# A change to a kernel

A Trainium2 kernel in raw Bass. Each change is traced through the code before it is run; then its result is given, and at the end why.

## The inputs

From the reference program:

~~~python
kernel_name = 'mk_prb_d1_jaxref_r8_3d9be5'
~~~

The reference program's inputs, by name, type and shape:

~~~text
L0_attn_x: float32 [16, 256, 128]
L0_attn_Wq: float32 [8, 8]
L0_attn_Wk: float32 [8, 8]
L0_attn_Wv: float32 [8, 8]
L0_ffn_gate_w: float32 [128, 16]
L0_ffn_gate_b: float32 [16]
L0_ffn_w1: float32 [16, 128, 176]
L0_ffn_b1: float32 [16, 176]
L0_ffn_w3: float32 [16, 128, 176]
L0_ffn_b3: float32 [16, 176]
L0_ffn_w2: float32 [16, 176, 128]
L0_ffn_b2: float32 [16, 128]
L0_ffn_sw1: float32 [128, 352]
L0_ffn_sb1: float32 [352]
L0_ffn_sw3: float32 [128, 352]
L0_ffn_sb3: float32 [352]
L0_ffn_sw2: float32 [352, 128]
L0_ffn_sb2: float32 [128]
~~~

## The kernel

This version passes the check below. Parts that the changes do not touch are left out, as marked.

~~~python
import concourse.bass as bass
from concourse import mybir
from contextlib import ExitStack
ALU = mybir.AluOpType
ACT = mybir.ActivationFunctionType
AX = mybir.AxisListType
F32 = mybir.dt.float32
F32R = mybir.dt.float32r
BF16 = mybir.dt.bfloat16
I32 = mybir.dt.int32
U32 = mybir.dt.uint32
P = 128
C, T = 16, 256
N = C * T
NT = N // P
GT = 4
NG = NT // GT
GW = GT * P
QT = 2 * GT
POOLED = (4, 5)
HT = NT // 2
H, D = 16, 8
NE, F = 16, 176
FH = F // 2
FP = 96
SP3 = 112
F2 = 2 * F
SF = 352
SCH = [(0, 128), (128, 128), (256, 96)]
NB = len(SCH)
NS = (2 * N + NE * (P - 1)) // P
UN = 20
FULL = 17
HELD = 4
BEHIND = 6
EHELD = 8
NP = (NS + 1) // 2
UP_BANK = (0, 2)
X_BANK, AT_BANK, DN_BANK = (2, 5, 5, 5, 5, 6), 7, 4
ROW = P + 16
TOK, CWT = P + 1, P + 2
RS = N // P + 1
ND = NS - 2 * N // P
NSL = NE * RS + ND
NZ = NE + ND
PB = 8
PP = P // PB
NZC = (NZ + PB - 1) // PB * PB
CL, NC = 2, NT // 2
YX = 8
DONE = (HT, HT + 8, HT + 12, HT + 14, NT)
LV = len(DONE) + 1
TAIL = tuple((c, 2) for c in range(0, C - 2, 2)) + ((C - 2, 1), (C - 1, 1))
LOOP_ADDS = (0, 1, 2, 3, 4)
TAIL_PE = 5
TAIL_DVE = (6, 7, 8)
ADD_AT = tuple(range(64, 84))
COVER = tuple((2 * t * P + NE * (P - 1)) // P for t in DONE)
FETCH = {67: (0,), 69: (1,), 71: (2,), 73: (3,)}
FINAL = {6: 3, 7: 4, 8: 5}
NW = 11
KEPT = 5
WP = P - 1
EARLY = ((2, 3), (5, 6))
EG = 7
G_BANK = (4, 7)
PACE_UP = {0: 4, 1: 5, 4: 6, 14: 8, 18: 9, 20: 10, 23: 11, 25: 12, 27: 13, 42: 16, 43: 17, 48: 18, 49: 19, 54: 20, 56: 21, 58: 22, 59: 23, 62: 24}
PACE_Y = {12: 1, 17: 2, 22: 3, 28: 4, 29: 5, 34: 6, 35: 7, 37: 8}
PACE_Z = {10: 1, 16: 2, 39: 4, 46: 5, 52: 6}
EPS = 1e-5
BIG = 3.0e38
WQ = NE * F2 // NW
NBIAS = NE * F2
K_ID, K_BLK, K_U, K_ONE = 0, 128, 256, 384
K_REV = 512
K_SLOT = K_REV + NE
K_EOFF = K_SLOT + 1
K_TOK = K_EOFF + NE
K_TOK2 = K_TOK + NT
K_PAD = K_TOK2 + NT
K_RND = K_PAD + NZC
K_STEP = K_RND + LV * NE
K_GW = K_STEP + LV * NE
K_GB = K_GW + NE
K_SB = K_GB + NE
K_HL = K_SB + 2 * NB
KW = K_HL + NE
WARM = 9
NY = 2 * N + NZ * P
class Chain:
    def __init__(self, eng, sem):
        self.eng, self.sem, self.base, self.n = eng, sem, 0, 0
    def did(self, ins):
        ins.then_inc(self.sem, 1)
        self.n += 1
    def sync(self, ins=None):
        if ins is not None:
            self.did(ins)
        self.eng.wait_ge(self.sem, self.base + self.n)
    def turn(self, start, it, per):
        self.base, self.n = start + it * per, 0
    def after(self, total):
        self.base, self.n = 0, total
def build(nc, d):
    ctx = ExitStack()
    with ctx:
        def sb(name, shape, dt=F32):
            return ctx.enter_context(nc.sbuf_tensor(name, shape, dt))
        def sem(name):
            return ctx.enter_context(nc.semaphore(name))
        xslot = nc.dram_tensor("xslot", (NSL * P, ROW), F32).ap()
        ydram = nc.dram_tensor("ydram", (NY, P), F32).ap()
        vdram = nc.dram_tensor("vdram", (1, C * P), F32).ap()
        bdram = nc.dram_tensor("bdram", (2, NBIAS), F32).ap()
        wdram = nc.dram_tensor("wdram", (1, NBIAS), F32).ap()
# ... lines 116 to 118 left out
        X = sb("X", [P, NT, P])
        XR = sb("XR", [P, NT, ROW])
# ... lines 121 to 170 left out
        sS = sb("sS", [P, 2, NB, GW])
# ... lines 172 to 174 left out
        def landing(c, w):
            flat, n = (XR[:].rearrange("p t r -> p (t r)"), c) if c < YX else (xnT, c - YX)
            return flat[:, n * 2 * CL * P:(n + w) * 2 * CL * P].rearrange("p (t k e) -> p t k e", k=2, e=P)
        RX = fw[:, 0:UN * ROW].rearrange("p (u r) -> p u r", r=ROW)
        prod_w = prod[:].rearrange("p b w -> p (b w)")
# ... lines 180 to 184 left out
        PS = ctx.enter_context(nc.psum_tensor("PS", [P, 8, 512], F32))
# ... lines 186 to 188 left out
        def over_e(col):
            return col.rearrange("p (t a) -> p t a", a=1).to_broadcast([P, HT, NE])
        l_x = [sem(f"l_x{g}") for g in range(NG)]
        l_kc, l_ws, l_sw, l_s2, l_w2, l_b = (sem(n) for n in ("l_kc", "l_ws", "l_sw", "l_s2", "l_w2", "l_b"))
        cd, ca, cp = sem("cd"), sem("ca"), sem("cp")
# ... lines 194 to 198 left out
        s_cum, s_tot, s_rk, s_em, s_idx, s_cw, s_pad, s_sl, s_slt = (
            sem(n) for n in ("s_cum", "s_tot", "s_rk", "s_em", "s_idx", "s_cw", "s_pad", "s_sl", "s_slt"))
        s_up, s_sg, s_si, s_sm, s_z, s_zc, s_zt, s_za = (sem(n) for n in ("s_up", "s_sg", "s_si", "s_sm", "s_z", "s_zc", "s_zt", "s_za"))
        s_at, s_ax = sem("s_at"), sem("s_ax")
        k_s1, k_r1 = (sem(n) for n in ("k_s1", "k_r1"))
        d_sc = [[[sem(f"d_sc{k}{h}{q}") for q in range(2)] for h in range(2)] for k in range(2)]
        d_rx = [sem(f"d_rx{u}") for u in range(UN // 2)]
        d_y = [sem(f"d_y{u}") for u in range(UN)]
        r_tp, r_xh, r_xl, r_up, r_sg, r_a, r_at, r_att, r_dn, r_y = (
            sem(n) for n in ("r_tp", "r_xh", "r_xl", "r_up", "r_sg", "r_a", "r_at", "r_att", "r_dn", "r_y"))
        d_yl = [sem(f"d_yl{i}") for i in range(len(TAIL))]
        d_o = sem("d_o")
        r_f, r_fs = sem("r_f"), sem("r_fs")
        s_fin, s_l1, s_l2 = sem("s_fin"), sem("s_l1"), sem("s_l2")
        s_land = sem("s_land")
        s_wh, s_wl = sem("s_wh"), sem("s_wl")
        l_wn, k_wn, d_wn, d_wb, d_wa = (sem(n) for n in ("l_wn", "k_wn", "d_wn", "d_wb", "d_wa"))
        s_f1, s_f2 = sem("s_f1"), sem("s_f2")
        s_alt, k_tok = sem("s_alt"), sem("k_tok")
        x_v = d["x"].rearrange("(c p b) e -> p c (b e)", p=P, b=CL)
        out_v = d["out"].rearrange("(c p b) e -> p c (b e)", p=P, b=CL)
        y_v = ydram[0:2 * N, :].rearrange("(p t k) e -> p t k e", t=NT, k=2)
        xs_v = xslot.rearrange("(s p) r -> s p r", p=P)
        def steps(run, between={}):
            for p in range(-1, NP + 2):
                if p in between:
                    between[p]()
                run(p)
        def has(p):
            return 0 <= p < NP
        def width(p):
            return min(2, NS - 2 * p)
        def ups(p, lo, hi):
            return PS[:, UP_BANK[p % 2]:UP_BANK[p % 2] + width(p), lo:hi]
        def x_bank(p):
            return PS[:, X_BANK[p if p < 4 else 4 + p % 2], 0:width(p) * P]
        def z_bank(g):
            return 5 if g < 2 else 4 if g < NG - 1 else 6
        block = ctx.enter_context(nc.Block(no_gpsimd_drain=True))
        @block.sync
        def _(sp):
            def load_x(g):
                sp.dma_start(X[:, g * GT:(g + 1) * GT, :].rearrange("p (c b) e -> p c (b e)", b=CL),
                             x_v[:, g * GT // CL:(g + 1) * GT // CL, :]).then_inc(l_x[g], 16)
            for g in range(2):
                load_x(g)
            sp.dma_start(wneg[:], d["w13"][WP:P, :].rearrange("a (p w) -> (a p) w", p=P)).then_inc(l_wn, 16)
            load_x(2)
            sp.dma_start(kc[:], d["kc"]).then_inc(l_kc, 16)
            load_x(3)
            sp.dma_start(sw13[:], d["sw13"]).then_inc(l_sw, 16)
            for g in range(4, NG):
                load_x(g)
            sp.dma_start(wbd[:].rearrange("p a b -> p (a b)"), d["wqk"]).then_inc(l_ws, 16)
            sp.dma_start(sw2[:, 0:2, :], d["sw2"][0:256, :].rearrange("(c p) n -> p c n", p=P)).then_inc(l_s2, 16)
            sp.dma_start(sw2[0:SP3, 2, :], d["sw2"][256:256 + SP3, :]).then_inc(l_s2, 16)
            sp.dma_start(braw[:], d["biases"]).then_inc(l_b, 16)
            sp.wait_ge(k_wn, 1)
            sp.dma_start(wdram.rearrange("a (p w) -> (a p) w", p=P), wneg[:]).then_inc(d_wn, 16)
            sp.wait_ge(k_fz, 2)
            fz_v = fz.rearrange("p (c w) -> p c w", w=PB * ROW)
            for q in range(NE, NZ, PB):
                n = min(PB, NZ - q)
                sp.dma_start(xs_v[NE * RS + q - NE:NE * RS + q - NE + n].rearrange("s (p b) r -> (s p) (b r)", b=PB),
                             fz_v[0:n * PP, q // PB, :]).then_inc(d_fill, 16)
            sp.wait_ge(d_wn, 16)
            sp.dma_start(w13, wdram.to_broadcast([P, NBIAS])).then_inc(d_wb, 16)
            sp.wait_ge(k_bl, 1)
            for k, part in enumerate((bhi, blo)):
                sp.dma_start(bdram[k].rearrange("(p w) -> p w", p=P), part[:].bitcast(F32)).then_inc(d_bst, 16)
            sp.wait_ge(s_vs, 1)
# ... lines 270 to 288 left out
            def scattered(h):
                for k in range(2):
                    for q in range(2):
                        sp.wait_ge(d_sc[k][h][q], 16 * QT)
            held = [sp.alloc_register(f"slot{v}") for v in range(HELD)]
            def load(j, u, used):
                if j % HELD == 0:
                    n = min(HELD, NS - j)
                    sp.reg_load(held[0:n], emi[1:2, j:j + n])
                if used is not None:
                    sp.wait_ge(d_y[u], 16 * used)
                sl = sp.snap(held[j % HELD], min_val=0, max_val=NSL - 1)
                sp.dma_start(RX[:, u, :], xs_v[bass.ds(sl, 1)].rearrange("s p r -> p (s r)")).then_inc(d_rx[u // 2], 16)
# ... lines 302 to 310 left out
            def fetch(i):
                c, w = TAIL[i]
                sp.dma_start(landing(c, w), y_v[:, c * CL:(c + w) * CL, :, :]).then_inc(d_yl[i], 16)
# ... lines 314 to 324 left out
            def store_added(i):
                c, w = TAIL[i]
                sp.wait_ge(s_l2, 2 * LOOP_ADDS.index(i) + 2)
                sp.dma_start(out_v[:, c:c + w, :],
                             X[:, c * CL:(c + w) * CL, :].rearrange("p (c b) e -> p c (b e)", b=CL)).then_inc(d_o, 16)
# ... lines 330 to 345 left out
        def _(pool):
            ch = Chain(pool, cp)
            def landed(j):
                pool.wait_ge(d_y[j % UN], 16 * (j // UN + 1))
                pool.sem_inc(s_land, 1)
# ... lines 351 to 363 left out
                             kc[:, K_PAD:K_PAD + NZC].bitcast(I32).rearrange("p (s a) -> p s a", a=1)).then_inc(k_fz, 1)
            ch.did(pool.tensor_copy(XR[:, :, TOK:TOK + 1].bitcast(I32),
                                    kc[:, K_TOK:K_TOK + NT].bitcast(I32).rearrange("p (s a) -> p s a", a=1)))
            pool.tensor_copy(alt[:, :, 0:1].bitcast(I32),
                             kc[:, K_TOK2:K_TOK2 + NT].bitcast(I32).rearrange("p (s a) -> p s a", a=1)).then_inc(k_tok, 1)
            pool.wait_ge(l_ws, 16)
            pool.tensor_tensor(wbd[:], wbd[:], kc[:, K_BLK:K_BLK + P].rearrange("p (a b) -> p a b", a=1)
                               .to_broadcast([P, 3, P]), ALU.mult).then_inc(k_wbd, 1)
            for g in POOLED:
                pool.wait_ge(s_rs, g // 2 + 1)
                for t in range(g * GT, (g + 1) * GT):
                    ins = pool.tensor_scalar(XR[:, t, 0:P], X[:, t, :], mv[:, t, 0:1], rstd[:, t:t + 1],
                                             ALU.subtract, ALU.mult)
                ins.then_inc(s_xp, 1)
            pool.wait_ge(d_wb, 16)
            pool.dma_start(w13, d["w13"], accum_op=ALU.add, max_dma_last_dim=NBIAS).then_inc(d_wa, 16)
            ch.sync()
            n = 0
            for h in range(2):
                for k in range(2):
                    pool.wait_ge(s_idx, 2 * h + k + 1)
                    pool.wait_ge(s_cw, 2 * h + k + 1)
                    for q in range(2):
                        part = slice(h * HT + q * QT, h * HT + (q + 1) * QT)
                        if k == 1:
                            pool.wait_ge(s_alt, 2 * (2 * h + q) + 2)
                        for t in range(part.start, part.stop):
                            if n in PACE_UP:
                                pool.wait_ge(s_up, PACE_UP[n])
                            if n in PACE_Y:
                                pool.wait_ge(s_y, PACE_Y[n])
                            if n in PACE_Z:
                                pool.wait_ge(s_z, PACE_Z[n])
                            pool.indirect_dma_start(xslot, bass.IndirectOffsetOnAxis(ap=idx[:, k, t:t + 1], axis=0),
                                                    XR[:, t, :], None).then_inc(d_sc[k][h][q], 16)
                            n += 1
            for p in range(NP):
                pool.wait_ge(r_y, p + 1)
                for j in range(2 * p, 2 * p + width(p)):
                    v = j % UN
                    if j >= BEHIND:
                        landed(j - BEHIND)
                    pool.indirect_dma_start(ydram, bass.IndirectOffsetOnAxis(ap=RX[:, v, TOK:TOK + 1].bitcast(I32), axis=0),
                                            yb[:, v, :], None).then_inc(d_y[v], 16)
            for j in range(NS - BEHIND, NS):
                landed(j)
        @block.vector
        def _(dve):
            ch = Chain(dve, cd)
            def stats(g):
                dve.wait_ge(l_x[g], 16)
                for t in range(g * GT, (g + 1) * GT):
                    ins = dve.bn_stats(st[:, t, :], X[:, t, :])
                ch.sync(ins)
                for t in range(g * GT, (g + 1) * GT):
                    ins = dve.bn_aggr(mv[:, t, :], st[:, t, :])
                ins.then_inc(s_var, 1)
            def invert(q):
                dve.wait_ge(s_std, q + 1)
                v = rstd[:, q * QT:(q + 1) * QT]
                dve.reciprocal(v, v).then_inc(s_rs, 1)
            def norm(g):
                dve.wait_ge(s_rs, g // 2 + 1)
                for t in range(g * GT, (g + 1) * GT):
                    ins = dve.tensor_scalar(XR[:, t, 0:P], X[:, t, :], mv[:, t, 0:1], rstd[:, t:t + 1],
                                            ALU.subtract, ALU.mult)
                ins.then_inc(s_xn, 1)
            def half(h):
                return slice(h * HT, (h + 1) * HT)
            def flat(v, h):
                return v[:, half(h)].rearrange("p t e -> p (t e)")
            def first(h):
                v = half(h)
                at = PS[:, G_BANK[h], 0:HT * NE].rearrange("p (t e) -> p t e", e=NE)
                dve.wait_ge(s_gl, (h + 1) * NG // 2)
                ch.sync(dve.tensor_reduce(sm[:, MX, v], at, AX.X, ALU.max))
                dve.tensor_tensor(lg[:, v], at, over_e(sm[:, MX, v]), ALU.subtract).then_inc(s_dl, 1)
# ... lines 441 to 447 left out
            def second(h):
                v = half(h)
                dve.tensor_reduce(sm[:, MX2, v], lg2[:, v], AX.X, ALU.max).then_inc(s_m2, 1)
                dve.wait_ge(s_m2, h + 1)
                ch.sync(dve.tensor_tensor(eq[:, v], lg2[:, v], over_e(sm[:, MX2, v]), ALU.is_equal))
                ch.sync(dve.tensor_tensor(eq[:, v], eq[:, v], rev_b, ALU.mult))
            def third(h):
                v = half(h)
                ch.sync(dve.tensor_reduce(sm[:, R2, v], eq[:, v], AX.X, ALU.max))
                ch.sync(dve.tensor_tensor(m2[:, v], over_e(sm[:, R2, v]), rev_b, ALU.is_equal))
                ch.sync(dve.tensor_tensor(mbf[:, h], m1[:, v].rearrange("p t e -> p e t"),
                                          m2[:, v].rearrange("p t e -> p e t"), ALU.add))
            def weigh(h):
                v = half(h)
                dve.wait_ge(s_exg, 2 * h + 2)
                ch.sync(dve.tensor_reduce(sm[:, SUM, v], ex[:, v], AX.X, ALU.add))
                dve.reciprocal(XR[:, v, CWT:CWT + 1], sm[:, SUM, v].rearrange("p (t a) -> p t a", a=1)).then_inc(s_cw, 1)
                dve.wait_ge(s_cw, 2 * h + 1)
                dve.tensor_tensor(alt[:, v, 1:2], sm[:, CW2, v].rearrange("p (t a) -> p t a", a=1),
                                  XR[:, v, CWT:CWT + 1], ALU.mult).then_inc(s_cw, 1)
            def rank(h):
                dve.wait_ge(k_keep, 1)
                dve.tensor_tensor_scan(cum[:, h].rearrange("p e t -> p (e t)"), keep.rearrange("p e t -> p (e t)"),
                                       mbf[:, h].rearrange("p e t -> p (e t)"), 0.0, ALU.mult, ALU.add).then_inc(s_cum, 1)
            def index(k, h):
                v = half(h)
                m, r = ((m1, R1), (m2, R2))[k]
                dve.wait_ge(s_rk, h + 1)
                if k:
                    dve.wait_ge(s_idx, 2 * h + k)
                ch.sync(dve.tensor_tensor(eq[:, v], PS[:, 4, h * HT * NE:(h + 1) * HT * NE].rearrange("p (e t) -> p t e", e=NE),
                                          m[:, v], ALU.mult))
                dve.tensor_reduce(idx[:, k, v], eq[:, v], AX.X, ALU.max).then_inc(s_idx, 1)
# ... lines 481 to 509 left out
            dve.tensor_tensor(blo[:], braw[:], bhi[:].bitcast(F32), ALU.subtract).then_inc(k_bl, 1)
            def slot_table():
                level, ends, left = (se[:, k, :] for k in range(3))
                lv, lf, size = (v.rearrange("p (k e) -> p k e", e=NE) for v in (level, left, sz[:]))
                slot_no = kc[0:NS, K_SLOT:K_SLOT + 1]
                dve.wait_ge(s_tot, 1)
                dve.tensor_tensor(padr[:], PS[0:1, 4, (LV - 1) * NE:LV * NE], kc[0:1, K_EOFF:K_EOFF + NE], ALU.add).then_inc(s_pad, 1)
                ch.sync(dve.tensor_tensor(ntl[:], PS[:, 4, 0:LV * NE], kc[:, K_RND:K_RND + LV * NE], ALU.add))
                ch.sync(dve.tensor_scalar(ntl[:], ntl[:], 7, None, ALU.arith_shift_right))
                ch.sync(dve.tensor_copy(level, ntl[:]))
                ch.did(dve.tensor_copy(size[:, 0, :], lv[:, 0, :]))
                ch.did(dve.tensor_tensor(size[:, 1:LV, :], lv[:, 1:LV, :], lv[:, 0:LV - 1, :], ALU.subtract))
                ch.sync(dve.tensor_scalar(left, level, -1.0, float(RS), ALU.mult, ALU.add))
                ch.did(dve.tensor_tensor(lf[:, 1:LV, 0:NE - 1], lf[:, 1:LV, 0:NE - 1], lv[:, 0:LV - 1, 1:NE], ALU.add))
                ch.did(dve.scalar_tensor_tensor(out=lf[:, 0:LV - 1, NE - 1], in0=lv[:, 0:LV - 1, 0], scalar=-float(NE * RS),
                                                in1=lf[:, 0:LV - 1, NE - 1], op0=ALU.add, op1=ALU.add))
                ch.sync(dve.tensor_tensor_scan(ends, kc[:, K_ONE:K_ONE + LV * NE], sz[:], 0.0, ALU.mult, ALU.add))
                ch.sync(dve.tensor_tensor(ge[:, 2, :], slot_no.to_broadcast([NS, LV * NE]), ends[0:NS], ALU.is_ge))
                ch.did(dve.tensor_tensor(ge[:, 0, :], ge[:, 2, :], kc[0:NS, K_STEP:K_STEP + LV * NE], ALU.mult))
                ch.sync(dve.tensor_tensor(ge[:, 1, :], ge[:, 2, :], left[0:NS], ALU.mult))
                ch.sync(dve.tensor_reduce(slf[:], ge[:, 0:2, :], AX.X, ALU.add))
                ch.sync(dve.tensor_scalar(slf[:, 0:1], slf[:, 0:1], float(NE - 1), float(F2), ALU.min, ALU.mult))
                dve.tensor_tensor(slf[:, 1:2], slf[:, 1:2], slot_no, ALU.add).then_inc(s_sl, 1)
            def final_waits():
                reach = se[0:1, 1, :].rearrange("p (k e) -> p k e", e=NE)[:, LV - len(FINAL):LV, NE - 1:NE]
                dve.tensor_scalar(fin[:].rearrange("p (k j) -> p k j", j=1), reach, 1.0, None, ALU.max).then_inc(s_fin, 1)
            def second_place(h, q):
                v = slice(h * HT + q * QT, h * HT + (q + 1) * QT)
                dve.wait_ge(k_tok, 1)
                dve.wait_ge(d_sc[0][h][q], 16 * QT)
                dve.tensor_copy(XR[:, v, TOK:TOK + 1].bitcast(I32), alt[:, v, 0:1].bitcast(I32)).then_inc(s_alt, 1)
                dve.wait_ge(s_cw, 2 * h + 2)
                dve.tensor_copy(XR[:, v, CWT:CWT + 1], alt[:, v, 1:2]).then_inc(s_alt, 1)
            def slots():
                dve.wait_ge(s_slt, 1)
                dve.tensor_copy(emi[:], PS[0:2, 4, LV * NE:LV * NE + NS]).then_inc(s_em, 1)
            def gated(g, b):
                for c, (_, m) in enumerate(SCH):
                    dve.wait_ge(s_si, g * NB + c + 1)
                    for w in (slice(0, GW // 2), slice(GW // 2, GW)):
                        ins = dve.tensor_tensor(sS[0:m, b, c, w], sS[0:m, b, c, w], sG[0:m, b, c, w], ALU.mult)
                    ins.then_inc(s_sm, 1)
            def gated_up(g, c):
                m, k, b = SCH[c][1], (c + g) % 2, g % 2
                dve.wait_ge(s_sg, g * NB + c + 2 * NB + 1)
                dve.scalar_tensor_tensor(out=sS[0:m, b, c, :], in0=PS[0:m, 2 + k, :], scalar=sbc[0:m, c, 1:2],
                                         in1=sS[0:m, b, c, :], op0=ALU.add, op1=ALU.mult).then_inc(s_sm, 1)
            def add_z(g):
                dve.wait_ge(s_zt, g + 1)
                v = X[:, g * GT:(g + 1) * GT, :].rearrange("p t e -> p (t e)")
                dve.tensor_tensor(v, PS[:, z_bank(g), :], v, ALU.add).then_inc(s_za, 1)
            def attend_product(g, k):
                c = g * 2 + k
                prv = pr[:, c, :].rearrange("p (b h) -> p b h", b=2).rearrange(
                    "p b (h a) -> p b h a", a=1).to_broadcast([P, 2, H, D])
                vbv = Vb[:, c:c + 1, :].rearrange("p a (h e) -> p a h e", h=H).to_broadcast([P, 2, H, D])
                return dve.tensor_tensor(ap[:, k, :].rearrange("p (b h e) -> p b h e", b=2, h=H), prv, vbv, ALU.mult)
            def attend_part(n):
                c = n // 2
                if n % 2 == 0:
                    if c >= 2:
                        dve.wait_ge(s_ax, c - 1)
                    attend_product(c // 2, c % 2).then_inc(s_at, 1)
                else:
                    dve.wait_ge(s_at, c + 1)
                    dve.wait_ge(s_za, c // 2 + 1)
                    v = X[:, c * CL:(c + 1) * CL, :].rearrange("p t e -> p (t e)")
                    dve.tensor_tensor(v, ap[:, c % 2, :], v, ALU.add).then_inc(s_ax, 1)
            def score(g):
                dve.wait_ge(s_y, g + 1)
                if g >= 2:
                    ch.sync()
                dve.tensor_tensor(prod[:, g % 2, :].rearrange("p (t e) -> p t e", t=GT),
                                  PS[:, 6 + g % 2, :].rearrange("p (t e) -> p t e", t=GT),
                                  XR[:, g * GT:(g + 1) * GT, 0:P], ALU.mult).then_inc(s_pr, 1)
            def tally(g):
                dve.wait_ge(s_pr, g + 1)
                ch.did(dve.tensor_reduce(sc[:, g * GT * H:(g + 1) * GT * H],
                                         prod[:, g % 2, :].rearrange("p (r d) -> p r d", d=D), AX.X, ALU.add))
            def split(q):
                dve.wait_ge(s_wh, q + 1)
                for at in (q * WQ, q * WQ + WQ // 2):
                    cols = slice(at, at + WQ // 2)
                    ins = dve.tensor_tensor(w13l[0:WP, cols], w13[0:WP, cols], w13h[0:WP, cols].bitcast(F32), ALU.subtract)
                ins.then_inc(s_wl, 1)
            def shift_scores():
                ch.sync()
                sc_v = sc[:].rearrange("p (c r) -> p c r", c=C)
                ch.sync(dve.tensor_reduce(mxa[:], sc_v.rearrange("p c r -> p r c"), AX.X, ALU.max))
                dve.tensor_tensor(sd[:], sc_v, mxa[:].rearrange("p (a r) -> p a r", a=1).to_broadcast([P, C, 2 * H]),
                                  ALU.subtract).then_inc(s_ds, 1)
            def shares():
                dve.wait_ge(s_exa, 1)
                ch.sync(dve.tensor_reduce(mxa[:], pr.rearrange("p c r -> p r c"), AX.X, ALU.add))
                ch.sync(dve.reciprocal(mxa[:], mxa[:]))
                ch.sync(dve.tensor_tensor(pr, pr,
                                          mxa[:].rearrange("p (a r) -> p a r", a=1).to_broadcast([P, C, 2 * H]), ALU.mult))
                dve.wait_ge(d_vb, 16)
            gated(0, 0)
            first(1)
            second(1)
            gated(1, 1)
            add_z(0)
            weigh(1)
            gated_up(2, 0)
            third(1)
            gated_up(2, 1)
            rank(1)
            add_z(1)
            score(0)
            second_place(0, 0)
            index(0, 1)
            index(1, 1)
            tally(0)
            gated_up(2, 2)
            split(0)
            gated_up(3, 0)
            score(1)
            tally(1)
            gated_up(3, 1)
            split(1)
            score(2)
            slot_table()
            second_place(0, 1)
            gated_up(3, 2)
            split(2)
            score(3)
            slots()
            final_waits()
            tally(2)
            score(4)
            tally(3)
            tally(4)
            split(3)
            add_z(2)
            gated_up(4, 0)
            gated_up(4, 1)
            score(5)
            score(6)
            tally(5)
            gated_up(4, 2)
            tally(6)
            score(7)
            tally(7)
            shift_scores()
            split(4)
            add_z(3)
            shares()
            gated_up(5, 0)
            gated_up(5, 1)
            split(5)
            add_z(4)
            gated_up(5, 2)
            split(6)
            gated_up(6, 0)
            split(7)
            gated_up(6, 1)
            second_place(1, 0)
            gated_up(6, 2)
            split(8)
            add_z(5)
            gated_up(7, 0)
            gated_up(7, 1)
            split(9)
            gated_up(7, 2)
            split(10)
            dve.wait_ge(s_wl, NW)
            def low(p):
                q, w = 2 * (p % 2), width(p)
                dve.wait_ge(r_xh, p + 1)
                dve.tensor_tensor(rxl[:, q:q + w, :].rearrange("p b e -> p (b e)"), x_bank(p),
                                  rxh[:, q:q + w, :].rearrange("p b e -> p (b e)").bitcast(F32), ALU.subtract).then_inc(r_xl, 1)
            def run(p):
                if has(p):
                    q, w = 2 * (p % 2), width(p)
                    dve.wait_ge(r_sg, p + 1)
                    dve.tensor_tensor(ra[:, q:q + w, :], sg[:, q:q + w, :], ups(p, F, F2), ALU.mult).then_inc(r_a, 1)
                if has(p + 2):
                    low(p + 2)
                if has(p - 2):
                    w, v = width(p - 2), 2 * (p - 2) % UN
                    dve.wait_ge(r_dn, p - 1)
                    dve.tensor_tensor(yb[:, v:v + w, :], PS[:, DN_BANK, 0:w * P].rearrange("p (b e) -> p b e", e=P),
                                      RX[:, v:v + w, CWT:CWT + 1].to_broadcast([P, w, P]), ALU.mult).then_inc(r_y, 1)
            def dense_six():
                add_z(6)
            def add_rows(n):
                i, b, k = LOOP_ADDS[n // 4], n // 2 % 2, n % 2
                c, w = TAIL[i]
                o = X[:, (c + b) * CL:(c + b + 1) * CL, :]
                rows = landing(c, w)[:, b * CL:(b + 1) * CL, k, :]
                if k:
                    dve.wait_ge(s_l1, n // 2 + 1)
                else:
                    dve.wait_ge(d_yl[i], 16)
                dve.tensor_tensor(o, rows, o, ALU.add).then_inc(s_l2 if k else s_l1, 1)
            low(0)
            for p in range(-1, NP + 2):
                if p == 0:
                    dve.wait_ge(s_z, NG - 1)
                if p == 1:
                    second_place(1, 1)
                    dense_six()
                    dve.wait_ge(s_z, NG)
                    dve.memset(turned[64:96], 1.0).then_inc(k_r1, 1)
                if p == 2:
                    add_z(7)
                run(p)
                if 2 <= p < 2 + C:
                    attend_part(2 * p - 4)
                    attend_part(2 * p - 3)
                for n, at in enumerate(ADD_AT):
                    if at // 2 == p:
                        add_rows(n)
            for n, i in enumerate(TAIL_DVE):
                c, w = TAIL[i]
                o = X[:, c * CL:(c + w) * CL, :]
                dve.wait_ge(d_yl[i], 16)
                dve.tensor_tensor(o, landing(c, w)[:, :, 0, :], o, ALU.add).then_inc(s_f1, 1)
                dve.wait_ge(s_f1, n + 1)
                dve.tensor_tensor(o, o, landing(c, w)[:, :, 1, :], ALU.add).then_inc(s_f2, 1)
        @block.scalar
        def _(act):
            def early(n):
                g, c = n // NB, n % NB
                m = SCH[c][1]
                act.wait_ge(s_up, n + 1)
                act.activation(sS[0:m, g, c, :], PS[0:m, EARLY[n % 2][0], :], ACT.Identity, bias=sbc[0:m, c, 0:1]).then_inc(s_sg, 1)
                act.activation(sG[0:m, g, c, :], PS[0:m, EARLY[n % 2][1], :], ACT.Identity, bias=sbc[0:m, c, 1:2]).then_inc(s_sg, 1)
            def silus(g):
                for c, (_, m) in enumerate(SCH):
                    act.wait_ge(s_sg, 2 * (g * NB + c) + 2)
                    act.activation(sS[0:m, g, c, :], sS[0:m, g, c, :], ACT.Silu).then_inc(s_si, 1)
            def shifted_exp(h):
                act.wait_ge(s_dl, h + 1)
                v = slice(h * HT, (h + 1) * HT)
                act.activation(ex[:, v, :].rearrange("p t e -> p (t e)"), lg[:, v, :].rearrange("p t e -> p (t e)"), ACT.Exp).then_inc(s_exg, 1)
            def deviation(q):
                act.wait_ge(s_var, 2 * q + 2)
                act.activation(rstd[:, q * QT:(q + 1) * QT], mv[:, q * QT:(q + 1) * QT, 1], ACT.Sqrt,
                               bias=eps[:, 0:1]).then_inc(s_std, 1)
            def copies(g):
                act.wait_ge(s_tp, g + 1)
                for k in range(2):
                    act.activation(xnT[:, g * GW + k * T:g * GW + (k + 1) * T], PS[:, g % 2, k * T:(k + 1) * T],
                                   ACT.Copy, accum_out=xsum[:, 2 * g + k:2 * g + k + 1]).then_inc(s_xt, 1)
            def second_exp(h):
                act.wait_ge(s_m2, h + 1)
                act.activation(sm[:, CW2, h * HT:(h + 1) * HT], sm[:, MX2, h * HT:(h + 1) * HT], ACT.Exp).then_inc(s_exg, 1)
            def gates(g, c):
                m, b = SCH[c][1], g % 2
                k = (c + g) % 2
                act.wait_ge(s_up, g * NB + c + 1)
                act.activation(sS[0:m, b, c, :], PS[0:m, k, :], ACT.Silu, bias=sbc[0:m, c, 0:1]).then_inc(s_sg, 1)
            def z_copy(g):
                act.wait_ge(s_z, g + 1)
                act.activation(zT[:, g % 2, :], PS[:, z_bank(g), :], ACT.Copy).then_inc(s_zc, 1)
            def high(q):
                if q == 0:
                    act.wait_ge(d_wa, 16)
                cols = slice(q * WQ, (q + 1) * WQ)
                act.activation(w13h[0:WP, cols], w13[0:WP, cols], ACT.Copy).then_inc(s_wh, 1)
# ... lines 772 to 780 left out
            copies(3)
            deviation(2)
            early(1)
            deviation(3)
            shifted_exp(0)
            early(2)
            early(3)
            second_exp(0)
            copies(4)
            early(4)
            copies(5)
            act.wait_ge(l_b, 16)
            act.activation(bhi[:], braw[:], ACT.Copy).then_inc(k_bh, 1)
            silus(0)
            copies(6)
            copies(7)
            early(5)
            act.wait_ge(k_mbd, 1)
            act.activation(mbd[:], PS[:, 0, 0:P], ACT.Copy).then_inc(k_mbd, 1)
            act.wait_ge(s_v, 1)
            act.activation(vS[:], PS[0:C, 1, 0:P], ACT.Copy).then_inc(s_vs, 1)
            silus(1)
            shifted_exp(1)
            second_exp(1)
            z_copy(0)
            gates(2, 0)
            gates(2, 1)
            z_copy(1)
            gates(2, 2)
            gates(3, 0)
            high(0)
            gates(3, 1)
            high(1)
            gates(3, 2)
            high(2)
            high(3)
            z_copy(2)
            gates(4, 0)
            gates(4, 1)
            gates(4, 2)
            high(4)
            act.wait_ge(s_ds, 1)
            act.activation(pr.rearrange("p c r -> p (c r)"), sd[:].rearrange("p c r -> p (c r)"), ACT.Exp,
                           scale=float(P) ** -0.5).then_inc(s_exa, 1)
            z_copy(3)
            gates(5, 0)
            gates(5, 1)
            high(5)
            z_copy(4)
            gates(5, 2)
            gates(6, 0)
            high(6)
            high(7)
            z_copy(5)
            gates(6, 1)
            gates(6, 2)
            high(8)
            gates(7, 0)
            gates(7, 1)
            high(9)
            gates(7, 2)
            high(10)
            def upper(p):
                q, w = 2 * (p % 2), width(p)
                act.wait_ge(r_tp, p + 1)
                act.activation(rxh[:, q:q + w, :].rearrange("p b e -> p (b e)"), x_bank(p), ACT.Copy).then_inc(r_xh, 1)
            def run(p):
                if has(p):
                    q, w = 2 * (p % 2), width(p)
                    act.wait_ge(r_up, p + 1)
                    act.activation(sg[:, q:q + w, :], ups(p, 0, F), ACT.Silu).then_inc(r_sg, 1)
                if has(p + 2):
                    upper(p + 2)
                if has(p - 1):
                    b, w = (p - 1) % 2, width(p - 1)
                    act.wait_ge(r_at, p)
                    if p == 1:
                        act.wait_ge(k_r1, 1)
                    act.activation(raT[0:FH, b, 0:2 * w * P], PS[0:FH, AT_BANK, 0:2 * w * P], ACT.Copy).then_inc(r_att, 1)
            upper(0)
            steps(run, {0: lambda: z_copy(6), 1: lambda: z_copy(7)})
            c, w = TAIL[TAIL_PE]
            act.wait_ge(r_f, 1)
            act.activation(X[:, c * CL:(c + w) * CL, :].rearrange("p t e -> p (t e)"), PS[:, 0, :], ACT.Copy).then_inc(r_fs, 1)
            act.wait_ge(r_fs, 1)
            act.dma_start(out_v[:, c:c + w, :],
                          X[:, c * CL:(c + w) * CL, :].rearrange("p (c b) e -> p c (b e)", b=CL)).then_inc(d_o, 16)
            c, w = TAIL[TAIL_DVE[0]]
            act.wait_ge(s_f2, 1)
            act.dma_start(out_v[:, c:c + w, :],
                          X[:, c * CL:(c + w) * CL, :].rearrange("p (c b) e -> p c (b e)", b=CL)).then_inc(d_o, 16)
        @block.tensor
        def _(pe):
            def turn(g):
                if g in POOLED:
                    pe.wait_ge(s_xp, POOLED.index(g) + 1)
                else:
                    pe.wait_ge(s_xn, g + 1 - sum(o < g for o in POOLED))
                if g >= 2:
                    pe.wait_ge(s_xt, 2 * g - 2)
                for t in range(GT):
                    ins = pe.transpose(PS[:, g % 2, t * P:(t + 1) * P], XR[:, g * GT + t, 0:P], ident)
                ins.then_inc(s_tp, 1)
            def bias(h):
                pe.matmul(PS[:, G_BANK[h], 0:HT * NE].rearrange("p (t e) -> p t e", e=NE), kc[0:1, K_ONE:K_ONE + P],
                          gb.rearrange("p (a e) -> p a e", a=1).to_broadcast([1, HT, NE]), start=True, stop=False)
            def logits(g):
                pe.wait_ge(s_xt, 2 * g + 2)
                for t in range(g * GT, (g + 1) * GT):
                    k = t % HT
                    ins = pe.matmul(PS[:, G_BANK[t // HT], k * NE:(k + 1) * NE], xnT[:, t * P:(t + 1) * P], gw, start=False, stop=(k == HT - 1))
                ins.then_inc(s_gl, 1)
            def rank(h):
                at = PS[:, 4, h * HT * NE:(h + 1) * HT * NE].rearrange("p (e t) -> p e t", e=NE)
                pe.wait_ge(k_bf, 1)
                pe.wait_ge(s_cum, h + 1)
                pe.matmul(at, lbf[:], mbf[:, h], start=True, stop=False)
                pe.matmul(at, obf[0:2, :], eob[:].rearrange("p (e a) -> p e a", a=1).to_broadcast([2, NE, HT]), start=False, stop=False)
                if h:
                    pe.matmul(at, obf[:], cum[:, 0, :, HT - 1:HT].to_broadcast([P, NE, HT]), start=False, stop=False)
                pe.matmul(at, obf[:], cum[:, h], start=False, stop=True).then_inc(s_rk, 1)
            def project(g):
                if g >= 2:
                    pe.wait_ge(s_pr, g - 1)
                for t in range(GT):
                    tile = g * GT + t
                    ins = pe.matmul(PS[:, 6 + g % 2, t * P:(t + 1) * P], xnT[:, tile * P:(tile + 1) * P], mbd[:],
                                    start=True, stop=True)
                ins.then_inc(s_y, 1)
            def up(g, c):
                f, m = SCH[c]
                k = (c + g) % 2
                if g == 2 and c < 2:
                    pe.wait_ge(s_sg, 4 * NB - 2)
                else:
                    pe.wait_ge(s_sm, g * NB + c - 1)
                xv = xnT[:, g * GW:(g + 1) * GW]
                pe.matmul(PS[0:m, k, :], sw1[:, f:f + m], xv, start=True, stop=True)
                pe.matmul(PS[0:m, 2 + k, :], sw3[:, f:f + m], xv, start=True, stop=True).then_inc(s_up, 1)
            def early(n):
                f, m = SCH[n % NB]
                if n >= 2:
                    pe.wait_ge(s_sg, 2 * n - 2)
                xv = xnT[:, (n // NB) * GW:(n // NB + 1) * GW]
                pe.matmul(PS[0:m, EARLY[n % 2][0], :], sw1[:, f:f + m], xv, start=True, stop=True)
                pe.matmul(PS[0:m, EARLY[n % 2][1], :], sw3[:, f:f + m], xv, start=True, stop=True).then_inc(s_up, 1)
            def down(g):
                b = g % 2
                pe.wait_ge(s_sm, g * NB + NB)
                if g == 2:
                    pe.wait_ge(s_em, 1)
                elif g and g < NG - 1:
                    pe.wait_ge(s_za, g)
                for c, (_, m) in enumerate(SCH):
                    k = m + (c == NB - 1)
                    ins = pe.matmul(PS[:, z_bank(g), :], sw2[0:k, c, :], sS[0:k, b, c, :], start=(c == 0), stop=(c == NB - 1))
                ins.then_inc(s_z, 1)
            def back(g):
                pe.wait_ge(s_zc, g + 1)
                for t in range(GT):
                    ins = pe.transpose(PS[:, z_bank(g), t * P:(t + 1) * P], zT[:, g % 2, t * P:(t + 1) * P], ident)
                ins.then_inc(s_zt, 1)
            pe.wait_ge(k_warm, 2)
            for _ in range(WARM):
                pe.matmul(PS[:, 3, 0:2 * P], prod[:, 0, 0:P], prod[:, 0, 0:2 * P], start=True, stop=True)
            pe.wait_ge(l_kc, 16)
            turn(0)
            bias(0)
            turn(1)
            logits(0)
            logits(1)
            pe.wait_ge(l_sw, 16)
            early(0)
            turn(2)
            turn(3)
            early(1)
            logits(2)
            logits(3)
            early(2)
            early(3)
            turn(4)
            early(4)
            bias(1)
            logits(4)
            turn(5)
            rank(0)
            early(5)
            logits(5)
            turn(6)
            turn(7)
            logits(6)
            logits(7)
            pe.wait_ge(k_wbd, 1)
            pe.wait_ge(s_xt, 2 * NG)
            pe.matmul(PS[:, 0, 0:P], wbd[:, 0, :], wbd[:, 1, :], start=True, stop=True).then_inc(k_mbd, 1)
            pe.matmul(PS[0:C, 1, 0:P], xsum[:], wbd[:, 2, :], start=True, stop=True).then_inc(s_v, 1)
            pe.wait_ge(s_sg, 4 * NB)
            pe.wait_ge(k_s1, 1)
            pe.wait_ge(l_s2, 32)
            down(0)
            pe.wait_ge(k_mbd, 2)
            up(2, 0)
            back(0)
            project(0)
            pe.wait_ge(s_vs, 1)
            up(2, 1)
            down(1)
            pe.wait_ge(s_dl, 2)
            project(1)
            up(2, 2)
            back(1)
            rank(1)
            up(3, 0)
            pe.wait_ge(s_idx, 4)
            for k in range(LV):
                at = PS[:, 4, k * NE:(k + 1) * NE]
                ins = pe.matmul(at, obf[:], cum[:, 0, :, HT - 1], start=True, stop=(k < 2))
                if k >= 2:
                    ins = pe.matmul(at, obf[:], cum[:, 1, :, DONE[k - 1] - HT - 1], start=False, stop=True)
            ins.then_inc(s_tot, 1)
            project(2)
            up(3, 1)
            up(3, 2)
            up(4, 0)
            project(3)
            pe.wait_ge(s_sl, 1)
            pe.matmul(PS[0:2, 4, LV * NE:LV * NE + NS], slf[:], ident[0:NS, 0:NS], start=True, stop=True).then_inc(s_slt, 1)
            project(4)
            up(4, 1)
            down(2)
            project(5)
            project(6)
            back(2)
            up(4, 2)
            project(7)
            down(3)
            up(5, 0)
            back(3)
            up(5, 1)
            down(4)
            up(5, 2)
            back(4)
            up(6, 0)
            down(5)
            up(6, 1)
            back(5)
            up(6, 2)
            up(7, 0)
            up(7, 1)
            up(7, 2)
            pe.wait_ge(s_sm, NG * NB - 1)
            held = [pe.alloc_register(f"expert{v}") for v in range(EHELD)]
            def read_experts(p):
                v, n = 2 * p % EHELD, min(4, NS - 2 * p)
                pe.reg_load(held[v:v + n], emi[0:1, 2 * p:2 * p + n])
            value = {}
            def expert(j):
                value[j] = pe.snap(held[j % EHELD], min_val=0, max_val=(NE - 1) * F2)
                return value[j]
            def turn_rows(p):
                if 2 <= p <= 4:
                    pe.wait_ge(r_xl, p)
                v = 2 * p
                pe.wait_ge(d_rx[v % UN // 2], 32 * (v // UN) + 16 * width(p))
                for i in range(width(p)):
                    j = v + i
                    ins = pe.transpose(x_bank(p)[:, i * P:(i + 1) * P], RX[:, j % UN, 1:P + 1], ident)
                ins.then_inc(r_tp, 1)
            def run(p):
                if has(p):
                    q = 2 * (p % 2)
                    if p == 0:
                        pe.wait_ge(s_wl, NW)
                        pe.wait_ge(s_sm, NG * NB)
                        pe.wait_ge(d_bup, 32)
                        pe.wait_ge(l_w2, 16)
# ... lines 1057 to 1067 left out
                if has(p - 1):
                    q = 2 * ((p - 1) % 2)
                    pe.wait_ge(r_a, p)
                    if p == 1:
                        pe.wait_ge(s_pr, NG)
                    else:
                        pe.wait_ge(r_att, p - 1)
                    for i in range(width(p - 1)):
# ... lines 1076 to 1079 left out
                if has(p - 2):
# ... lines 1081 to 1083 left out
                    if p == 2:
                        pe.wait_ge(s_za, NG)
                    if p > 2:
                        pe.wait_ge(r_y, p - 2)
# ... lines 1088 to 1095 left out
            def last_two():
                down(7)
                back(6)
            turn_rows(0)
            steps(run, {0: lambda: down(6), 1: last_two, 2: lambda: back(7)})
            pe.wait_ge(r_a, NP)
            c, w = TAIL[TAIL_PE]
# ... lines 1103 to 1107 left out
def constants():
# ... lines 1109 to 1127 left out
    k[:, K_STEP + NE - 1:K_STEP + (LV - 1) * NE:NE] = 1 - NE
    return k
def arrays_of(inp):
    import numpy as np
# ... lines 1132 to 1148 left out
    r = {
        "x": a["L0_attn_x"].reshape(N, P),
        "kc": kc,
        "wqk": np.concatenate([np.tile(a["L0_attn_Wq"], (H, H)), np.tile(a["L0_attn_Wk"], (H, H)),
                               np.tile(a["L0_attn_Wv"].T, (H, H))], axis=1),
# ... lines 1154 to 1157 left out
    }
    return {n: np.ascontiguousarray(v) for n, v in r.items()}
def program(nc, arrays):
    d = {n: nc.dram_tensor(f"in_{n}", v.shape, mybir.dt.from_np(v.dtype), kind="ExternalInput").ap()
         for n, v in arrays.items()}
    d["out"] = nc.dram_tensor("out_0", (N, P), F32, kind="ExternalOutput").ap()
    build(nc, d)
def kernel(**inputs):
    import concourse.bacc as bacc
    from concourse.bass_utils import run_bass_kernel_spmd
    arrays = arrays_of(inputs)
    nc = bacc.Bacc("TRN2", target_bir_lowering=False, num_devices=1)
    program(nc, arrays)
    r = run_bass_kernel_spmd(nc, [{f"in_{n}": v for n, v in arrays.items()}], core_ids=[0])
    return r.results[0]["out_0"].reshape(C, T, P)
~~~

## The check

Each version is built for the chip and then run in the instruction-level simulator with its race detector on. The run must end, and the outputs must be finite and agree with the reference within bounds. A version can fail by a data race, a semaphore race, a deadlock, NaN or inf, wrong values, a read of memory that it has not written, or a refusal by the build. The simulator fills memory that was never written with NaN and refuses most reads of bytes that still belong to an earlier tile.

## Change 1, to the kernel above

~~~diff
--- before.py
+++ after.py
@@ -64,9 +64,10 @@
 EARLY = ((2, 3), (5, 6))
 EG = 7
 G_BANK = (4, 7)
-PACE_UP = {0: 4, 1: 5, 4: 6, 14: 8, 18: 9, 20: 10, 23: 11, 25: 12, 27: 13, 42: 16, 43: 17, 48: 18, 49: 19, 54: 20, 56: 21, 58: 22, 59: 23, 62: 24}
-PACE_Y = {12: 1, 17: 2, 22: 3, 28: 4, 29: 5, 34: 6, 35: 7, 37: 8}
-PACE_Z = {10: 1, 16: 2, 39: 4, 46: 5, 52: 6}
+PACE_UP = {0: 5, 2: 6, 14: 8, 18: 9, 21: 10, 22: 11, 26: 12, 27: 13, 31: 14, 34: 15, 38: 16, 42: 17, 44: 18, 45: 19, 49: 20, 51: 21, 52: 22, 54: 23, 55: 24}
+PACE_Y = {13: 1, 17: 2, 20: 3, 28: 4, 29: 5, 35: 6, 36: 7, 38: 8}
+PACE_Z = {11: 1, 16: 2, 24: 3, 33: 4, 41: 5, 48: 6}
+PACE_T = {12: 1, 19: 2, 26: 3, 35: 4, 43: 5, 49: 6}
 EPS = 1e-5
 BIG = 3.0e38
 WQ = NE * F2 // NW
@@ -233,7 +234,7 @@
         def x_bank(p):
             return PS[:, X_BANK[p if p < 4 else 4 + p % 2], 0:width(p) * P]
         def z_bank(g):
-            return 5 if g < 2 else 4 if g < NG - 1 else 6
+            return 5 if g < 3 else 4 if g < NG - 1 else 6
         block = ctx.enter_context(nc.Block(no_gpsimd_drain=True))
         @block.sync
         def _(sp):
@@ -394,6 +395,8 @@
                                 pool.wait_ge(s_y, PACE_Y[n])
                             if n in PACE_Z:
                                 pool.wait_ge(s_z, PACE_Z[n])
+                            if n in PACE_T:
+                                pool.wait_ge(s_zt, PACE_T[n])
                             pool.indirect_dma_start(xslot, bass.IndirectOffsetOnAxis(ap=idx[:, k, t:t + 1], axis=0),
                                                     XR[:, t, :], None).then_inc(d_sc[k][h][q], 16)
                             n += 1
@@ -615,64 +618,65 @@
             third(1)
             gated_up(2, 1)
             rank(1)
+            second_place(0, 0)
             add_z(1)
             score(0)
-            second_place(0, 0)
             index(0, 1)
             index(1, 1)
+            gated_up(2, 2)
+            gated_up(3, 0)
+            second_place(0, 1)
+            slot_table()
+            final_waits()
+            gated_up(3, 1)
             tally(0)
-            gated_up(2, 2)
-            split(0)
-            gated_up(3, 0)
             score(1)
             tally(1)
-            gated_up(3, 1)
-            split(1)
             score(2)
-            slot_table()
-            second_place(0, 1)
             gated_up(3, 2)
-            split(2)
+            add_z(2)
+            tally(2)
+            split(0)
+            slots()
             score(3)
-            slots()
-            final_waits()
-            tally(2)
+            gated_up(4, 0)
             score(4)
             tally(3)
+            split(1)
+            gated_up(4, 1)
             tally(4)
+            split(2)
             split(3)
-            add_z(2)
-            gated_up(4, 0)
-            gated_up(4, 1)
+            gated_up(4, 2)
+            add_z(3)
             score(5)
+            tally(5)
+            split(4)
             score(6)
-            tally(5)
-            gated_up(4, 2)
+            gated_up(5, 0)
             tally(6)
             score(7)
             tally(7)
             shift_scores()
-            split(4)
-            add_z(3)
+            gated_up(5, 1)
+            add_z(4)
+            second_place(1, 0)
+            gated_up(5, 2)
+            split(5)
+            split(6)
             shares()
-            gated_up(5, 0)
-            gated_up(5, 1)
-            split(5)
-            add_z(4)
-            gated_up(5, 2)
-            split(6)
             gated_up(6, 0)
+            gated_up(6, 1)
             split(7)
-            gated_up(6, 1)
-            second_place(1, 0)
+            second_place(1, 1)
+            add_z(5)
             gated_up(6, 2)
             split(8)
-            add_z(5)
             gated_up(7, 0)
+            split(9)
             gated_up(7, 1)
-            split(9)
+            split(10)
             gated_up(7, 2)
-            split(10)
             dve.wait_ge(s_wl, NW)
             def low(p):
                 q, w = 2 * (p % 2), width(p)
@@ -708,7 +712,6 @@
                 if p == 0:
                     dve.wait_ge(s_z, NG - 1)
                 if p == 1:
-                    second_place(1, 1)
                     dense_six()
                     dve.wait_ge(s_z, NG)
                     dve.memset(turned[64:96], 1.0).then_inc(k_r1, 1)
@@ -811,35 +814,35 @@
             high(0)
             gates(3, 1)
             high(1)
+            z_copy(2)
+            high(2)
             gates(3, 2)
-            high(2)
             high(3)
-            z_copy(2)
             gates(4, 0)
+            high(4)
             gates(4, 1)
+            z_copy(3)
             gates(4, 2)
-            high(4)
+            high(5)
+            gates(5, 0)
+            high(6)
+            z_copy(4)
+            gates(5, 1)
+            gates(5, 2)
             act.wait_ge(s_ds, 1)
             act.activation(pr.rearrange("p c r -> p (c r)"), sd[:].rearrange("p c r -> p (c r)"), ACT.Exp,
                            scale=float(P) ** -0.5).then_inc(s_exa, 1)
-            z_copy(3)
-            gates(5, 0)
-            gates(5, 1)
-            high(5)
-            z_copy(4)
-            gates(5, 2)
             gates(6, 0)
-            high(6)
+            z_copy(5)
             high(7)
-            z_copy(5)
             gates(6, 1)
             gates(6, 2)
             high(8)
             gates(7, 0)
+            high(9)
             gates(7, 1)
-            high(9)
+            high(10)
             gates(7, 2)
-            high(10)
             def upper(p):
                 q, w = 2 * (p % 2), width(p)
                 act.wait_ge(r_tp, p + 1)
@@ -927,7 +930,7 @@
             def down(g):
                 b = g % 2
                 pe.wait_ge(s_sm, g * NB + NB)
-                if g == 2:
+                if g == 3:
                     pe.wait_ge(s_em, 1)
                 elif g and g < NG - 1:
                     pe.wait_ge(s_za, g)
@@ -991,6 +994,7 @@
             back(1)
             rank(1)
             up(3, 0)
+            project(2)
             pe.wait_ge(s_idx, 4)
             for k in range(LV):
                 at = PS[:, 4, k * NE:(k + 1) * NE]
@@ -998,28 +1002,27 @@
                 if k >= 2:
                     ins = pe.matmul(at, obf[:], cum[:, 1, :, DONE[k - 1] - HT - 1], start=False, stop=True)
             ins.then_inc(s_tot, 1)
-            project(2)
             up(3, 1)
+            down(2)
             up(3, 2)
+            back(2)
             up(4, 0)
             project(3)
             pe.wait_ge(s_sl, 1)
             pe.matmul(PS[0:2, 4, LV * NE:LV * NE + NS], slf[:], ident[0:NS, 0:NS], start=True, stop=True).then_inc(s_slt, 1)
             project(4)
             up(4, 1)
-            down(2)
+            down(3)
+            up(4, 2)
+            back(3)
             project(5)
             project(6)
-            back(2)
-            up(4, 2)
+            up(5, 0)
             project(7)
-            down(3)
-            up(5, 0)
-            back(3)
+            down(4)
             up(5, 1)
-            down(4)
+            back(4)
             up(5, 2)
-            back(4)
             up(6, 0)
             down(5)
             up(6, 1)
~~~

### Trace

1. Hunks in order.
 - `PACE_UP/Y/Z` get new values and `PACE_T` is new. These are Pool waits on `s_up`, `s_y`, `s_z`, `s_zt`.
 - `z_bank(2)` goes from bank 4 to bank 5.
 - Pool gains `wait_ge(s_zt, PACE_T[n])`.
 - DVE order: `second_place`, `slot_table`, `final_waits`, `add_z`, `score`, `tally`, `split`, `gated_up`, `shares` are permuted. They touch XR, `prod`, X, w13l, sS and banks 2-7.
 - `second_place(1,1)` leaves the p==1 slot of the loop.
 - ACT order: `z_copy`, `high`, `gates` and the exp are permuted.
 - `down`: the `s_em` wait moves from g=2 to g=3.
 - PE order: `project(2)`, `down(2..4)`, `back(2..4)` are permuted.

2. Bank 5 with the new `z_bank(2)`. The earlier users are `early` (banks 5, 6) and z 0 and 1. `down(2)` now takes the branch `pe.wait_ge(s_za, g)`, so s_za >= 2, and `add_z(1)`, the last bank 5 reader, has completed. `z_copy(2)` waits s_z >= 3, `back(2)` waits s_zc >= 3, `add_z(2)` waits s_zt >= 3. The next bank 5 writer is `turn_rows(1)`. Before it PE passed `down(4)` with s_za >= 4, beyond `add_z(2)` at 3. Ordered.

3. Bank 4. Is `down(3)` allowed to overwrite it without `s_za` >= 3? The bank holds the totals (columns 0-95) and the slot transpose (columns 96-174, NS = 79). `slots()` reads the latter and raises `s_em`. `ntl`'s read is chained to `s_sl`, then `s_slt`, then `slots`. `down(3)` waits `s_em` >= 1. The z 2 data is in bank 5, so nothing about `add_z(2)` matters here. `down(4)` waits s_za >= 4, `down(5)` 5, `down(6)` 6. Closed by `if g == 3`.

4. sS double buffer. `gates(g, c)` writes `sS[b]` that `down(g-2)` reads, and waits only `s_up`. The protection is `z_copy(g-2)`, earlier on ACT, through s_z. New ACT order: `z_copy(2)` precedes `gates(4,0)`, `z_copy(3)` stands after `gates(4,1)` and before `gates(5,0)`, `z_copy(4)` precedes `gates(6,0)`, `z_copy(5)` precedes `gates(7,0)`. All four hold.

5. zT double buffer. `z_copy(2)` writes zT[0], read by `back(0)`. PE issues `back(0)` before `down(2)`, and the Trainium skill's TensorE page states that matmuls complete in program order, so s_z >= 3 covers it. Likewise `back(1)` precedes `down(3)`, `back(2)` precedes `down(4)`, `back(3)` precedes `down(5)`.

6. `prod` and banks 6, 7. `score(g)` overwrites prod[g%2], read by `tally(g-2)`. `score` has `ch.sync()` for g >= 2, which covers any tally already issued. Order: t0, s1, t1, s2, t2, s3, s4, t3, t4, s5, t5, s6, t6, s7, t7. `score(4)` follows t2, `score(5)` follows t3, `score(6)` follows t4, `score(7)` follows t5. `project(g)` waits s_pr >= g-1, so the bank is read first.

7. Does `slot_table` between `score(0)` and `tally(0)` hurt `prod[0]`, if a temporary lies inside `prod`? The tensor lines are left out. In the earlier order it ran with score(2) untallied, also prod[0] live and prod[1] free, and `score(3)` wrote prod[1] before `slots`. The new order has the same live half, so no printed line creates a new overlap. `final_waits` now precedes `slots`. It reads `se[0:1, 1]`, last written in a `ch.sync` op.

8. Scatter side. n runs 0-7 (h0 k0 q0), 8-15 (q1), 16-31 (k1), 32-47 (h1 k0), 48-63 (h1 k1). `second_place(0,0)` needs n <= 7: pace s_up 5 and 6, both `early` matmuls, independent of later DVE work. `second_place(0,1)` needs n <= 15: s_z 1, s_zt 1, s_y 1, s_up 8 (`up(2,1)`), all issued by PE before `up(3,0)`. Its 8 DMAs need the full 128 on `d_sc[0][0][1]`, so the overwrite of TOK and CWT is safe.

9. `second_place(1,0)` needs n <= 39: s_up 16 (`up(5,0)`), s_y 8, s_z 4, s_zt 4. DVE has passed `gated_up(5,1)` (s_up 17), `score(7)` and `add_z(4)` (s_zt 5). `second_place(1,1)` needs n <= 47: s_up 19, s_z 5, s_zt 5. DVE has passed `gated_up(6,1)` (s_up 20) and `add_z(4)`. The s_alt counts 2, 4, 6, 8 keep the order Pool expects in `2 * (2 * h + q) + 2`. n 48-55 need s_up <= 24, s_z 6, s_zt 6, all before the row loop. No cycle.

10. Walk of the three queues, first part. PE: `up(3,0)`, `project(2)` (s_pr 1 from `score(0)`), totals (s_idx 4). DVE reaches both before `slot_table` waits `s_tot`. `up(3,1)` needs s_sm 9 and `down(2)` s_sm 9, met by `gated_up(2,2)`, ahead of `slot_table`. `up(3,2)` needs 10, `gated_up(3,0)`. `back(2)` needs `z_copy(2)`, after `gates(3,1)` (s_up 11) and `high(1)`. `up(4,0)` needs 11. `project(3)` needs s_pr 2, `score(1)`, which needs only s_y 2.

11. Middle part. `project(4)` needs s_pr 3, `score(2)` on `project(2)`. `up(4,1)` needs s_sm 12, `gated_up(3,2)` on `gates(3,2)`, after `z_copy(2)`. `down(3)` needs `slots`, behind `add_z(2)` (s_zt 3), `tally(2)`, `split(0)`: all available. `up(4,2)` needs 13, after `score(3)`. `back(3)` needs `z_copy(3)`, after `gates(4,1)`. `project(6)` needs s_pr 5, `score(4)`. `up(5,0)` needs 14. `project(7)` needs s_pr 6, `score(5)`, behind `gated_up(4,2)` and `add_z(3)` (s_zt 4): both met by PE work already issued. `split(3)` needs s_wh 4, raised by `high(3)` ahead of `gates(4,0)`.

12. Last part. `down(4)` s_sm 15, s_za 4. `back(4)` needs `z_copy(4)`, after `gates(5,0)`. `up(6,0)` needs 17, `gated_up(5,1)`, after `shift_scores`. `down(5)` needs s_za 5 and s_sm 18, the latter behind `second_place(1,0)`, closed in step 9. `back(5)` needs `z_copy(5)`, after the exp (`s_ds` raised) and `gates(6,0)`. `up(6,2)` needs 19, behind `shares` (`s_exa`, `d_vb`). `shares` stands later than before; the SP lines feeding `d_vb` are left out. `add_z(5)` needs `back(5)`. `up(7,0)` 20, `up(7,1)` 21, `up(7,2)` 22. `split(8)`, `split(9)`, `split(10)` need `high(8)`, `high(9)`, `high(10)`, each ahead of the gate that DVE next needs. All close.

13. Counters. `gated_up(g,c)` waits 3g+c+7 on s_sg, and gates, z, split and high stay in index order, so every count keeps its meaning. Each of these semaphores has a single incrementing engine in the printed code. `w13` may be overlaid by RX in left-out lines; `s_wl` and `s_wh` still count 0..10 in order.

14. Weighing. The riskiest new access is `down(3)` and `down(2)` after the bank swap. They are closed by `if g == 3: wait_ge(s_em, 1)` and `wait_ge(s_za, 2)`. The risk of a hang from the permutation was walked and no cycle appears. What remains is left-out aliasing and SP waits. The forecast is a pass.

Verdict before the run: it passes the check (chance of passing: 90 in 100).

### Result

The version passed the check.

## Why change 1 passed

A near version failed with a data race:

~~~text
RaceCondition: Single-core race (core 0)
READ(sS) without proper synchronization with prior op WRITE(sS) which is Activation instruction #58, but this READ is only synchronized with Activation instructions through #56.
Prior Instruction I-2497 : ACT Activation wait:S[s_up]>=13 out=[dt.float32@sS_set:[[3072, 128], [1, 512]]] in=[dt.float32@PS_set:[[4096, 128], [1, 512]], dt.float32@kc_set+865:[[887, 128], [1, 1]], 1, 0] func=ActivationFunctionType.Silu  update:S[s_sg]++1
[cut]
~~~

From that version to this one (the hunks that bear on the fault; 4 others are left out):

~~~diff
--- before.py
+++ after.py
@@ -815,33 +815,33 @@
             gates(3, 1)
             high(1)
+            z_copy(2)
+            high(2)
             gates(3, 2)
-            high(2)
+            high(3)
             gates(4, 0)
-            high(3)
+            high(4)
             gates(4, 1)
-            z_copy(2)
-            high(4)
+            z_copy(3)
             gates(4, 2)
-            z_copy(3)
+            high(5)
             gates(5, 0)
+            high(6)
+            z_copy(4)
             gates(5, 1)
-            z_copy(4)
+            gates(5, 2)
             act.wait_ge(s_ds, 1)
             act.activation(pr.rearrange("p c r -> p (c r)"), sd[:].rearrange("p c r -> p (c r)"), ACT.Exp,
                            scale=float(P) ** -0.5).then_inc(s_exa, 1)
-            high(5)
-            gates(5, 2)
             gates(6, 0)
-            high(6)
+            z_copy(5)
             high(7)
-            z_copy(5)
             gates(6, 1)
             gates(6, 2)
             high(8)
             gates(7, 0)
+            high(9)
             gates(7, 1)
-            high(9)
+            high(10)
             gates(7, 2)
-            high(10)
             def upper(p):
                 q, w = 2 * (p % 2), width(p)
@@ -1004,24 +1004,24 @@
             ins.then_inc(s_tot, 1)
             up(3, 1)
+            down(2)
             up(3, 2)
+            back(2)
             up(4, 0)
             project(3)
+            pe.wait_ge(s_sl, 1)
+            pe.matmul(PS[0:2, 4, LV * NE:LV * NE + NS], slf[:], ident[0:NS, 0:NS], start=True, stop=True).then_inc(s_slt, 1)
             project(4)
             up(4, 1)
-            pe.wait_ge(s_sl, 1)
-            pe.matmul(PS[0:2, 4, LV * NE:LV * NE + NS], slf[:], ident[0:NS, 0:NS], start=True, stop=True).then_inc(s_slt, 1)
-            down(2)
+            down(3)
+            up(4, 2)
+            back(3)
             project(5)
             project(6)
-            back(2)
-            up(4, 2)
+            up(5, 0)
             project(7)
-            down(3)
-            up(5, 0)
-            back(3)
+            down(4)
             up(5, 1)
-            down(4)
+            back(4)
             up(5, 2)
-            back(4)
             up(6, 0)
             down(5)
~~~

The easiest break is the reuse of `sS[0]`. `gates(4, c)` writes the buffer that `down(2)` reads and waits only for `s_up`.

This version orders them twice. On ACT, `z_copy(2)`, with `act.wait_ge(s_z, g + 1)` at 3, now precedes `gates(4,0)`. On PE, `down(2)` now precedes `up(4,0)`, whose increment is the thirteenth of `s_up`. TensorE matmuls complete in program order, as the Trainium skill states, so `s_up` >= 13 already covers `down(2)`.

The near version lacked both. Its ACT order was `gates(4,0)`, `high(3)`, `gates(4,1)`, `z_copy(2)`, and its PE order put `up(4,0)` before `down(2)`. The message fits: the write waits `S[s_up]>=13`, reads PSUM bank 0 and writes slot 0, chunk 0 of `sS`, which is `gates(4,0)`. The unordered read is not named; likely it is `down(2)`. PE had then passed `up(4,1)`, which needs `s_sm` 12, hence `gates(3,2)`. That is two ACT instructions before `gates(4,0)`, matching #56 against #58.

In the kernel before the change `up(4,0)` also preceded `down(2)`; there `z_copy(2)` ahead of `gates(4,0)` alone protected the buffer. The deciding rule, that a buffer's last reader must be ordered before its next writer, comes from the code and the message.

On a chip. No chip run of this version is shown, and a pass in the simulator leaves that open.

The trace in hindsight. The forecast was right. Step 4 decided it: it asked what protects `sS` beyond `s_up` and found `z_copy(g-2)` ahead of `gates(g,0)` for groups 4 to 7. The near version breaks exactly this for group 4. Step 4 left out the second protection, `down(g-2)` ahead of `up(g,0)` on PE for the same groups. Step 14 ranked the bank 4 and 5 swap as the riskiest access, while the near run failed on `sS`. Step 7 (temporaries possibly inside `prod`), step 12 (`d_vb`) and step 13 (`w13` against RX) rested on left-out lines. The pass settles these doubts for the simulator only.

To carry over. When producer, consumer and copy calls are permuted across engine queues, check for each double buffer that the writer of group g is still behind the reader of group g-2, through a wait earlier on its own queue or through the semaphore it waits for.
